# Order of the start-up memsets on the GpSimd queue: the padding column of the transposed embedding table relative to the zeroed GRU state

A Trainium2 kernel in raw Bass, reviewed for correctness before it was run.

## The reference

~~~python
import numpy as np
import jax
import jax.numpy as jnp
def _softmax(x, axis=-1):
    return jax.nn.softmax(x, axis=axis)
def _gelu(x):
    return jax.nn.gelu(x, approximate=True)
def _silu(x):
    return jax.nn.silu(x)
def _sigmoid(x):
    return jax.nn.sigmoid(x)
def _layernorm(x, axis=-1, eps=1e-05):
    m = jnp.mean(x, axis=axis, keepdims=True)
    v = jnp.var(x, axis=axis, keepdims=True)
    return (x - m) / jnp.sqrt(v + eps)
def _scatter_add(tgt, idx, src, axis=0):
    return tgt.at[idx].add(src)
def _segment_sum(src, seg, n):
    return jax.ops.segment_sum(src, seg, n)
kernel_name = 'mk_rec_standalone_d1_rec_r8_c4306e'
def setup_inputs(seed: int=0):
    np.random.seed(seed)
    _w = jnp.asarray
    def _rec_inputs():
        import jax
        import jax.numpy as jnp
        _rk = jax.random.key(seed)
        r_input_ids = jnp.stack([jax.random.randint(jax.random.fold_in(jax.random.fold_in(_rk, 1), 0), (2048,), 106, 99921, jnp.int32), jax.random.randint(jax.random.fold_in(jax.random.fold_in(_rk, 1), 1), (2048,), 89, 99959, jnp.int32), jax.random.randint(jax.random.fold_in(jax.random.fold_in(_rk, 1), 2), (2048,), 2, 99940, jnp.int32), jax.random.randint(jax.random.fold_in(jax.random.fold_in(_rk, 1), 3), (2048,), 316, 99943, jnp.int32), jax.random.randint(jax.random.fold_in(jax.random.fold_in(_rk, 1), 4), (2048,), 169, 99593, jnp.int32), jax.random.randint(jax.random.fold_in(jax.random.fold_in(_rk, 1), 5), (2048,), 329, 99969, jnp.int32), jax.random.randint(jax.random.fold_in(jax.random.fold_in(_rk, 1), 6), (2048,), 114, 12496, jnp.int32), jax.random.randint(jax.random.fold_in(jax.random.fold_in(_rk, 1), 7), (2048,), 50, 99981, jnp.int32), jax.random.randint(jax.random.fold_in(jax.random.fold_in(_rk, 1), 8), (2048,), 92, 99987, jnp.int32), jax.random.randint(jax.random.fold_in(jax.random.fold_in(_rk, 1), 9), (2048,), 300, 99932, jnp.int32), jax.random.randint(jax.random.fold_in(jax.random.fold_in(_rk, 1), 10), (2048,), 24, 99983, jnp.int32), jax.random.randint(jax.random.fold_in(jax.random.fold_in(_rk, 1), 11), (2048,), 217, 99967, jnp.int32), jax.random.randint(jax.random.fold_in(jax.random.fold_in(_rk, 1), 12), (2048,), 96, 99965, jnp.int32), jax.random.randint(jax.random.fold_in(jax.random.fold_in(_rk, 1), 13), (2048,), 27, 99951, jnp.int32), jax.random.randint(jax.random.fold_in(jax.random.fold_in(_rk, 1), 14), (2048,), 333, 99890, jnp.int32), jax.random.randint(jax.random.fold_in(jax.random.fold_in(_rk, 1), 15), (2048,), 233, 99819, jnp.int32), jax.random.randint(jax.random.fold_in(jax.random.fold_in(_rk, 1), 16), (2048,), 104, 99995, jnp.int32), jax.random.randint(jax.random.fold_in(jax.random.fold_in(_rk, 1), 17), (2048,), 49, 99405, jnp.int32), jax.random.randint(jax.random.fold_in(jax.random.fold_in(_rk, 1), 18), (2048,), 173, 99990, jnp.int32), jax.random.randint(jax.random.fold_in(jax.random.fold_in(_rk, 1), 19), (2048,), 68, 99908, jnp.int32), jax.random.randint(jax.random.fold_in(jax.random.fold_in(_rk, 1), 20), (2048,), 58, 12490, jnp.int32), jax.random.randint(jax.random.fold_in(jax.random.fold_in(_rk, 1), 21), (2048,), 25, 99874, jnp.int32), jax.random.randint(jax.random.fold_in(jax.random.fold_in(_rk, 1), 22), (2048,), 14, 99866, jnp.int32), jax.random.randint(jax.random.fold_in(jax.random.fold_in(_rk, 1), 23), (2048,), 97, 99829, jnp.int32), jax.random.randint(jax.random.fold_in(jax.random.fold_in(_rk, 1), 24), (2048,), 185, 99903, jnp.int32), jax.random.randint(jax.random.fold_in(jax.random.fold_in(_rk, 1), 25), (2048,), 142, 99974, jnp.int32), jax.random.randint(jax.random.fold_in(jax.random.fold_in(_rk, 1), 26), (2048,), 64, 99770, jnp.int32), jax.random.randint(jax.random.fold_in(jax.random.fold_in(_rk, 1), 27), (2048,), 32, 99905, jnp.int32), jax.random.randint(jax.random.fold_in(jax.random.fold_in(_rk, 1), 28), (2048,), 89, 12462, jnp.int32), jax.random.randint(jax.random.fold_in(jax.random.fold_in(_rk, 1), 29), (2048,), 35, 99994, jnp.int32), jax.random.randint(jax.random.fold_in(jax.random.fold_in(_rk, 1), 30), (2048,), 203, 99911, jnp.int32), jax.random.randint(jax.random.fold_in(jax.random.fold_in(_rk, 1), 31), (2048,), 3, 99940, jnp.int32), jax.random.randint(jax.random.fold_in(jax.random.fold_in(_rk, 1), 32), (2048,), 15, 99969, jnp.int32), jax.random.randint(jax.random.fold_in(jax.random.fold_in(_rk, 1), 33), (2048,), 565, 99947, jnp.int32), jax.random.randint(jax.random.fold_in(jax.random.fold_in(_rk, 1), 34), (2048,), 221, 99937, jnp.int32), jax.random.randint(jax.random.fold_in(jax.random.fold_in(_rk, 1), 35), (2048,), 48, 99687, jnp.int32), jax.random.randint(jax.random.fold_in(jax.random.fold_in(_rk, 1), 36), (2048,), 85, 99979, jnp.int32), jax.random.randint(jax.random.fold_in(jax.random.fold_in(_rk, 1), 37), (2048,), 12, 12454, jnp.int32), jax.random.randint(jax.random.fold_in(jax.random.fold_in(_rk, 1), 38), (2048,), 37, 12499, jnp.int32), jax.random.randint(jax.random.fold_in(jax.random.fold_in(_rk, 1), 39), (2048,), 113, 99917, jnp.int32), jax.random.randint(jax.random.fold_in(jax.random.fold_in(_rk, 1), 40), (2048,), 6, 12492, jnp.int32), jax.random.randint(jax.random.fold_in(jax.random.fold_in(_rk, 1), 41), (2048,), 81, 99796, jnp.int32), jax.random.randint(jax.random.fold_in(jax.random.fold_in(_rk, 1), 42), (2048,), 37, 99799, jnp.int32), jax.random.randint(jax.random.fold_in(jax.random.fold_in(_rk, 1), 43), (2048,), 18, 99979, jnp.int32), jax.random.randint(jax.random.fold_in(jax.random.fold_in(_rk, 1), 44), (2048,), 146, 99921, jnp.int32), jax.random.randint(jax.random.fold_in(jax.random.fold_in(_rk, 1), 45), (2048,), 19, 12498, jnp.int32), jax.random.randint(jax.random.fold_in(jax.random.fold_in(_rk, 1), 46), (2048,), 67, 99859, jnp.int32), jax.random.randint(jax.random.fold_in(jax.random.fold_in(_rk, 1), 47), (2048,), 88, 12486, jnp.int32), jax.random.randint(jax.random.fold_in(jax.random.fold_in(_rk, 1), 48), (2048,), 199, 99913, jnp.int32), jax.random.randint(jax.random.fold_in(jax.random.fold_in(_rk, 1), 49), (2048,), 60, 99900, jnp.int32)], axis=1)
        r_input_mask = jax.random.randint(jax.random.fold_in(_rk, 2), (2048, 50), 1, 2, jnp.int32)
        return (r_input_ids, r_input_mask)
    r_input_ids, r_input_mask = _rec_inputs()
    def _L0_rec_setup():
        import jax, jax.numpy as jnp
        import numpy as np
        V = 12500
        H = 128
        B = 1024
        T = 50
        def _gru_scan(x, kernel, rec_kernel, bias):
            b_i, b_r = (bias[0], bias[1])
            xp = jnp.einsum('bth,hk->btk', x, kernel) + b_i
            def step(h, xt):
                rec = h @ rec_kernel + b_r
                xz, xr, xh = jnp.split(xt, 3, axis=-1)
                rz, rr, rh = jnp.split(rec, 3, axis=-1)
                z = jax.nn.sigmoid(xz + rz)
                r = jax.nn.sigmoid(xr + rr)
                hh = jnp.tanh(xh + r * rh)
                h_new = z * h + (1.0 - z) * hh
                return (h_new, h_new)
            h0 = jnp.zeros((x.shape[0], rec_kernel.shape[0]), dtype=x.dtype)
            _, hs = jax.lax.scan(step, h0, jnp.swapaxes(xp, 0, 1))
            return jnp.swapaxes(hs, 0, 1)
        key = jax.random.key(seed)
        k1, k2, k3, k4 = jax.random.split(key, 4)
        input_ids = jax.random.randint(k1, (B, T), 0, V + 1, dtype=jnp.int64)
        input_mask = jnp.ones((B, T), dtype=jnp.int64)
        emb_table = jax.random.normal(k2, (V + 1, H), dtype=jnp.float32) * 0.05
        gru_kernel = jax.random.normal(k3, (H, 3 * H), dtype=jnp.float32) * 0.05
        gru_rec_kernel = jax.random.normal(k4, (H, 3 * H), dtype=jnp.float32) * 0.05
        gru_bias = jnp.zeros((2, 3 * H), dtype=jnp.float32)
        return {'input_ids': input_ids, 'input_mask': input_mask, 'emb_table': emb_table, 'gru_kernel': gru_kernel, 'gru_rec_kernel': gru_rec_kernel, 'gru_bias': gru_bias}
    _L0_rec_all = _L0_rec_setup()
    _L0_rec_in = {k: v for k, v in _L0_rec_all.items() if k in ('emb_table', 'gru_kernel', 'gru_rec_kernel', 'gru_bias')}
    del _L0_rec_all
    return {'r_input_ids': r_input_ids, 'r_input_mask': r_input_mask, 'L0_rec_emb_table': _L0_rec_in['emb_table'], 'L0_rec_gru_kernel': _L0_rec_in['gru_kernel'], 'L0_rec_gru_rec_kernel': _L0_rec_in['gru_rec_kernel'], 'L0_rec_gru_bias': _L0_rec_in['gru_bias']}
def reference(r_input_ids, r_input_mask, L0_rec_emb_table, L0_rec_gru_kernel, L0_rec_gru_rec_kernel, L0_rec_gru_bias):
    import jax
    import jax.numpy as jnp
    def _L0_rec_ref(input_ids, input_mask, emb_table, gru_kernel, gru_rec_kernel, gru_bias):
        import jax, jax.numpy as jnp
        import numpy as np
        V = 12500
        H = 128
        B = 1024
        T = 50
        def _gru_scan(x, kernel, rec_kernel, bias):
            b_i, b_r = (bias[0], bias[1])
            xp = jnp.einsum('bth,hk->btk', x, kernel) + b_i
            def step(h, xt):
                rec = h @ rec_kernel + b_r
                xz, xr, xh = jnp.split(xt, 3, axis=-1)
                rz, rr, rh = jnp.split(rec, 3, axis=-1)
                z = jax.nn.sigmoid(xz + rz)
                r = jax.nn.sigmoid(xr + rr)
                hh = jnp.tanh(xh + r * rh)
                h_new = z * h + (1.0 - z) * hh
                return (h_new, h_new)
            h0 = jnp.zeros((x.shape[0], rec_kernel.shape[0]), dtype=x.dtype)
            _, hs = jax.lax.scan(step, h0, jnp.swapaxes(xp, 0, 1))
            return jnp.swapaxes(hs, 0, 1)
        x = emb_table[input_ids]
        hs = _gru_scan(x, gru_kernel, gru_rec_kernel, gru_bias)
        lengths = jnp.sum(input_mask, axis=1).astype(jnp.int32)
        last = jnp.take_along_axis(hs, (lengths - 1)[:, None, None], axis=1)[:, 0]
        logits = last @ emb_table.T
        return logits
    y = _L0_rec_ref(r_input_ids, r_input_mask, L0_rec_emb_table, L0_rec_gru_kernel, L0_rec_gru_rec_kernel, L0_rec_gru_bias)
    return y
_drawn_inputs = setup_inputs
def setup_inputs(seed=0):
    import zlib
    import numpy as np
    out = dict(_drawn_inputs(seed))
    spreads = {'L0_rec_gru_bias': (0.0, 0.1)}
    factors = {}
    for name, (base, spread) in spreads.items():
        noise = np.random.default_rng([zlib.crc32(name.encode()), seed]).standard_normal(out[name].shape)
        drawn = base * np.exp(spread * noise) if base else spread * noise
        out[name] = jnp.asarray(drawn.astype(out[name].dtype))
    for name, factor in factors.items():
        out[name] = (out[name] * factor).astype(out[name].dtype)
    return out
~~~

## The kernel before

This version failed with a data race:

~~~text
RaceCondition: Single-core race (core 0)
READ(embT_hi) without proper synchronization with prior op WRITE(embT_hi) which is Pool instruction #15, but this READ is only synchronized with Pool instructions through #14.
Prior Instruction I-642 :  PL Memset out=[dt.float32@embT_hi_set+12501:[[12502, 128], [1, 1]]] mode=Const constant=0 
Current Instruction I-1530 :  PE Matmult wait:S[s_lo]>=25 out=[dt.float32@x_ps_set:[[1024, 128], [1, 214]]] in=[dt.float32r@embT_hi_set+12288:[[12502, 128], [1, 214]], dt.float32r@state_hi_set:[[2048, 128], [1, 128]]] start_tensor_calc=True stop_tensor_calc=False tile_size=(128, 128) tile_position=(0, 0) 
~~~

~~~python
from contextlib import ExitStack
import concourse.bass as bass
from concourse import mybir
F32 = mybir.dt.float32
F32R = mybir.dt.float32r
I32 = mybir.dt.int32
U32 = mybir.dt.uint32
ALU = mybir.AluOpType
ACT = mybir.ActivationFunctionType
AX = mybir.AxisListType
P = 128
LANE = 512
CHUNK = 512
BANK = 512
BIG = 1.0e30
HUGE = 3.0e38
def gru_logits(nc, ids, mask, emb, w_in, w_rec, bias, out):
    B, T = ids.shape
    V, H = emb.shape
    G = 3 * H
    NT = B // P
    LANES = B // LANE
    TPL = LANE // P
    HALF = LANE // 2
    SETS = 2
    QS = 4
    FULL = V // CHUNK
    REST = V - FULL * CHUNK
    TPC = CHUNK // P
    VP = V + V % 2
    SLOTS = 4
    ROUNDS = FULL // SLOTS
    WHOLE = [(j, P) for j in range(TPC)]
    RAGGED = [(j, min(P, REST - j * P)) for j in range((REST + P - 1) // P)]
    BUFFERS = 8
    UPQ = BUFFERS // QS
    lanes = [(lane, 0, LANE) for lane in range(LANES)]
    half_a, half_b = (3, 0, HALF), (3, HALF, HALF)
    FIRST = [lanes[0], lanes[1], lanes[0], lanes[1]]
    SECOND = [lanes[2], half_a, lanes[2], half_b]
    THIRD = [half_a, half_b, half_a, half_b]
    K2 = T // 2
    K3 = 2 * K2
    K4 = K3 + T // 4
    BLOCKS = QS * K4 + 2
    assert H == P and LANES == 4 and T % 4 == 2 and UPQ == 2
    assert K2 == FULL + 1
    assert FULL % SLOTS == 0 and FULL == 2 * (K4 - K3)
    def tiles_of(blk):
        return blk[2] // P
    def phase_of(k):
        return FIRST if k < K2 else SECOND if k < K3 else THIRD
    def gathers(k, q):
        return sum(16 * tiles_of(phase_of(j)[q]) for j in range(k))
    table = nc.dram_tensor("gate_table", [V + 1, G], F32).ap()
    out_v = out.rearrange("(p n) v -> p n v", n=NT)
    with ExitStack() as ctx:
        def sb(name, shape, dt=F32):
            return ctx.enter_context(nc.sbuf_tensor(name, shape, dt))
        def psum(name, shape):
            return ctx.enter_context(nc.psum_tensor(name, shape, F32))
        def sem(name):
            return ctx.enter_context(nc.semaphore(name))
        ident = sb("ident", [P, P], F32R)
        w_in_sb = sb("w_in_sb", [P, G])
        w_in_hi = sb("w_in_hi", [P, G], F32R)
        w_in_lo = sb("w_in_lo", [P, G], F32R)
        w_rec_sb = sb("w_rec_sb", [P, G])
        w_rec_hi = sb("w_rec_hi", [P, G], F32R)
        w_rec_lo = sb("w_rec_lo", [P, G], F32R)
        bias_sb = sb("bias_sb", [P, 2, 3])
        zr_bias = sb("zr_bias", [P, 2])
        warm = sb("warm", [P, SETS])
        nan_row = sb("nan_row", [P, NT])
        index = sb("index", [P, BLOCKS, TPL], U32)
        index_now = sb("index_now", [P, QS, TPL], U32)
        gathered = sb("gathered", [P, QS, TPL, G], F32R)
        state = sb("state", [P, LANES, LANE])
        state_hi = sb("state_hi", [P, LANES, LANE], F32R)
        state_lo = sb("state_lo", [P, LANES, LANE], F32R)
        gates = sb("gates", [P, 3, SETS, LANE])
        kept = sb("kept", [P, SETS, LANE])
        emb_rows = sb("emb_rows", [P, SLOTS, TPC, H])
        embT_hi = sb("embT_hi", [P, VP], F32R)
        embT_lo = sb("embT_lo", [P, VP], F32R)
        logits = sb("logits", [P, BUFFERS, CHUNK])
        length = sb("length", [P, NT])
        last = sb("last", [P, NT])
        wrap = sb("wrap", [P, NT])
        bad = sb("bad", [P, NT])
        z_sb, r_sb, cand = gates[:, 0], gates[:, 1], gates[:, 2]
        table_rows = gates[:].rearrange("p a b c -> p (a b c)").rearrange("p (k n g) -> p k n g", k=2, n=TPC)
        rowsT_hi = state_hi[:, 2:4]
        rowsT_lo = state_lo[:, 2:4]
        freeze_row = state[0:1, 2, 0:G]
        scratch = logits[:].rearrange("p n v -> p (n v)")
        ids_sb = scratch[:, 0:NT * T].bitcast(I32)
        mask_sb = scratch[:, NT * T:2 * NT * T].bitcast(I32)
        row_f = scratch[:, 2 * NT * T:3 * NT * T]
        flag_f = scratch[:, 3 * NT * T:4 * NT * T]
        t_int = scratch[:, 4 * NT * T:(4 * NT + 1) * T].bitcast(I32)
        t_f32 = scratch[:, (4 * NT + 1) * T:(4 * NT + 2) * T]
        z_ps = psum("z_ps", [P, SETS, BANK])
        r_ps = psum("r_ps", [P, SETS, BANK])
        c_ps = psum("c_ps", [P, SETS, BANK])
        x_ps = psum("x_ps", [P, 2, CHUNK])
        s_ids = sem("s_ids")
        s_w_in = sem("s_w_in")
        s_small = sem("s_small")
        s_zeroed = sem("s_zeroed")
        s_ident = sem("s_ident")
        s_iota = sem("s_iota")
        s_bias = sem("s_bias")
        s_w_in_parts = sem("s_w_in_parts")
        s_w_rec_parts = sem("s_w_rec_parts")
        s_math = sem("s_math")
        s_freeze_row = sem("s_freeze_row")
        s_freeze_out = sem("s_freeze_out")
        s_emb = [sem(f"s_emb{s}") for s in range(SLOTS)]
        s_rowsT_ps = sem("s_rowsT_ps")
        s_rowsT_hi = sem("s_rowsT_hi")
        s_rowsT_lo = sem("s_rowsT_lo")
        s_proj = sem("s_proj")
        s_proj_dve = sem("s_proj_dve")
        s_proj_act = sem("s_proj_act")
        s_table = [sem(f"s_table{k}") for k in range(2)]
        s_index = [sem(f"s_index{q}") for q in range(QS)]
        s_go = sem("s_go")
        s_gather = [sem(f"s_gather{q}") for q in range(QS)]
        s_turned = sem("s_turned")
        s_rec = sem("s_rec")
        s_z_in = sem("s_z_in")
        s_r = sem("s_r")
        s_z = sem("s_z")
        s_scaled = sem("s_scaled")
        s_cand = sem("s_cand")
        s_kept = sem("s_kept")
        s_new = sem("s_new")
        s_start = sem("s_start")
        s_state = sem("s_state")
        s_state_hi = sem("s_state_hi")
        s_state_lo = sem("s_state_lo")
        s_rows = sem("s_rows")
        s_rowsT = sem("s_rowsT")
        s_hi = sem("s_hi")
        s_lo = sem("s_lo")
        s_unit = sem("s_unit")
        s_copied = [sem(f"s_copied{b}") for b in range(2)]
        s_out = [sem(f"s_out{q}") for q in range(QS)]
        s_last = [sem(f"s_last{n}") for n in range(BUFFERS)]
        UNITS2 = 2 * TPL * (FULL + 1)
        UNITS3 = 3 * TPL * (FULL + 1)
        PUTS = [K4 - K2 + (q < 2) for q in range(QS)]
        def emb_chunk(chunk):
            return emb[bass.ds(chunk * CHUNK, CHUNK), :].rearrange("(n p) h -> p n h", p=P)
        def ragged_rows(j, m):
            return slice(FULL * CHUNK + j * P, FULL * CHUNK + j * P + m)
        block = ctx.enter_context(nc.Block())
        @block.sync
        def _(sp):
            sp.dma_start(w_in_sb[:], w_in).then_inc(s_w_in, 16)
            for s in range(SLOTS):
                sp.dma_start(emb_rows[:, s], emb_chunk(s)).then_inc(s_emb[s], 16)
            sp.dma_start(ids_sb, ids.rearrange("(p n) t -> p (n t)", n=NT)).then_inc(s_ids, 16)
            sp.dma_start(mask_sb, mask.rearrange("(p n) t -> p (n t)", n=NT)).then_inc(s_ids, 16)
            sp.dma_start(w_rec_sb[:], w_rec).then_inc(s_small, 16)
            with nc.allow_non_contiguous_dma(reason="768 words of bias, once"):
                for k in range(2):
                    sp.dma_start(bias_sb[:, k, :], bias[k].rearrange("(g p) -> p g", p=P)).then_inc(s_small, 16)
            sp.wait_ge(s_freeze_row, 2)
            sp.dma_start(table[V:V + 1, :], freeze_row).then_inc(s_freeze_out, 16)
            def store_rows(chunk, k):
                sp.wait_ge(s_proj_dve, (chunk + 1) * (TPC // 2))
                sp.wait_ge(s_proj_act, (chunk + 1) * (TPC // 2))
                sp.dma_start(table[bass.ds(chunk * CHUNK, CHUNK), :].rearrange("(n p) g -> p n g", p=P),
                             table_rows[:, k]).then_inc(s_table[k], 16)
            with sp.Fori(0, ROUNDS - 1) as i:
                for s in range(SLOTS):
                    sp.wait_ge(s_rowsT_ps, SLOTS * i + s + 1)
                    sp.dma_start(emb_rows[:, s], emb_chunk(SLOTS * i + (SLOTS + s))).then_inc(s_emb[s], 16)
                    store_rows(SLOTS * i + s, s % 2)
            sp.wait_ge(s_rowsT_ps, FULL - SLOTS + 1)
            for j, m in RAGGED:
                sp.dma_start(emb_rows[0:m, 0, j, :], emb[ragged_rows(j, m), :]).then_inc(s_emb[0], 16)
            for s in range(SLOTS):
                store_rows(FULL - SLOTS + s, s % 2)
            sp.wait_ge(s_proj_dve, FULL * (TPC // 2) + 1)
            sp.wait_ge(s_proj_act, FULL * (TPC // 2) + 1)
            for j, m in RAGGED:
                sp.dma_start(table[ragged_rows(j, m), :], table_rows[0:m, 0, j, :]).then_inc(s_table[0], 16)
            def place_index(k, q, blk, done):
                if done is not None:
                    sp.wait_ge(s_gather[q], done)
                n = tiles_of(blk)
                sp.dma_start(index_now[:, q, 0:n],
                             index[:, bass.ds(QS * k + q, 1), 0:n].rearrange("p a n -> p (a n)")).then_inc(s_index[q], 16)
            def place_next(k0, k, q):
                blk = phase_of(k0)[q]
                place_index(k + 1, q, blk, (k - (k0 - 1)) * (16 * tiles_of(blk)) + gathers(k0, q))
            def put(k, q, n, v0, width):
                for j in range(UPQ):
                    sp.wait_ge(s_copied[j], (k - K2) * QS + q + 1)
                sp.dma_start(out_v[:, n:n + UPQ, bass.ds(v0, width)],
                             logits[:, q * UPQ:(q + 1) * UPQ, 0:width]).then_inc(s_out[q], 16)
            sp.wait_ge(s_math, MATH_STEPS)
            for q in range(QS):
                place_index(0, q, FIRST[q], None)
            sp.wait_ge(s_rowsT_ps, FULL + 1)
            for j, m in RAGGED:
                sp.dma_start(emb_rows[0:m, 0, j, :], emb[ragged_rows(j, m), :]).then_inc(s_rows, 16)
            for q in range(QS):
                place_next(0, 0, q)
            with sp.Fori(1, K2 - 1) as k:
                sp.wait_ge(s_rowsT, k)
                sp.dma_start(emb_rows[:, 0], emb_chunk(k - 1)).then_inc(s_rows, 16)
                for q in range(QS):
                    place_next(0, k, q)
            sp.wait_ge(s_rowsT, K2 - 1)
            sp.dma_start(emb_rows[:, 0], emb_chunk(K2 - 2)).then_inc(s_rows, 16)
            for q in range(QS):
                place_index(K2, q, SECOND[q], gathers(K2, q))
            for q in range(QS):
                place_next(K2, K2, q)
                put(K2, q, q * UPQ, FULL * CHUNK, REST)
            with sp.Fori(1, K3 - K2 - 1) as i:
                for q in range(QS):
                    place_next(K2, i + K2, q)
                    put(i + K2, q, q * UPQ, (i - 1) * CHUNK, CHUNK)
            for q in range(QS):
                place_index(K3, q, THIRD[q], gathers(K3, q))
                put(K3 - 1, q, q * UPQ, (K3 - K2 - 2) * CHUNK, CHUNK)
            with sp.Fori(0, K4 - K3 - 1) as i:
                for q in range(QS):
                    place_next(K3, i + K3, q)
                    put(i + K3, q, 2 * TPL + (q % 2) * UPQ, (2 * i + q // 2) * CHUNK, CHUNK)
            for q in range(QS):
                if q < 2:
                    place_next(K3, K4 - 1, q)
                put(K4 - 1, q, 2 * TPL + (q % 2) * UPQ, (FULL - 2 + q // 2) * CHUNK, CHUNK)
            for q in range(2):
                put(K4, q, 2 * TPL + q * UPQ, FULL * CHUNK, REST)
            def put_last(i, u, v0, width):
                n = (u + UNITS3) % BUFFERS
                tile = 3 * TPL + u % TPL
                sp.wait_ge(s_copied[u % 2], i * (BUFFERS // 2) + (UNITS3 + u) // 2 + 1)
                sp.dma_start(out_v[:, tile:tile + 1, bass.ds(v0, width)], logits[:, n:n + 1, 0:width]).then_inc(s_last[n], 16)
            with sp.Fori(0, FULL // 2) as i:
                for u in range(BUFFERS):
                    put_last(i, u, (2 * i + u // TPL) * CHUNK, CHUNK)
            for u in range(TPL):
                put_last(FULL // 2, u, FULL * CHUNK, REST)
            for q in range(QS):
                sp.wait_ge(s_out[q], 16 * PUTS[q])
            for n in range(BUFFERS):
                more = (n - UNITS3) % BUFFERS < TPL
                sp.wait_ge(s_last[n], 16 * (FULL // 2 + more))
        @block.gpsimd
        def _(pool):
            nc.gpsimd.memset(ident[:].bitcast(F32), 0.0).then_inc(s_zeroed, 1)
            nc.gpsimd.iota(t_int, pattern=[[1, T]], base=0, channel_multiplier=0).then_inc(s_iota, 1)
            pool.wait_ge(s_zeroed, 1)
            nc.gpsimd.affine_select(out=ident[:], in_=ident[:].bitcast(F32), compare_op=ALU.not_equal, fill=1.0, base=0,
                                    pattern=[[-1, P]], channel_multiplier=1).then_inc(s_ident, 1)
            for lane in range(2):
                nc.gpsimd.memset(state[:, lane], 0.0)
                nc.gpsimd.memset(state_hi[:, lane].bitcast(F32), 0.0)
                nc.gpsimd.memset(state_lo[:, lane].bitcast(F32), 0.0).then_inc(s_start, 1)
            if VP > V:
                nc.gpsimd.memset(embT_hi[:, V:VP].bitcast(F32), 0.0)
                nc.gpsimd.memset(embT_lo[:, V:VP].bitcast(F32), 0.0)
            pool.wait_ge(s_table[0], 16 * (FULL // 2 + len(RAGGED)))
            pool.wait_ge(s_table[1], 16 * (FULL // 2))
            pool.wait_ge(s_freeze_out, 16)
            def gather(k, q, blk, first=False):
                if not first:
                    pool.wait_ge(s_turned, (k - 1) * QS + q + 1)
                pool.wait_ge(s_index[q], 16 * (k + 1))
                pool.sem_inc(s_go, 1)
                for n in range(tiles_of(blk)):
                    nc.gpsimd.indirect_dma_start(
                        gathered[:, q, n, :].bitcast(F32), None, table,
                        bass.IndirectOffsetOnAxis(ap=index_now[:, q, n:n + 1], axis=0)).then_inc(s_gather[q], 16)
            for q in range(QS):
                gather(0, q, FIRST[q], first=True)
            with pool.Fori(1, K2) as k:
                for q in range(QS):
                    gather(k, q, FIRST[q])
            with pool.Fori(K2, K3) as k:
                for q in range(QS):
                    gather(k, q, SECOND[q])
            with pool.Fori(K3, K4) as k:
                for q in range(QS):
                    gather(k, q, THIRD[q])
            for q in range(2):
                gather(K4, q, THIRD[q])
        @block.tensor
        def _(pe):
            pe.wait_ge(s_ident, 1)
            def turn_rows(bank, slot, tiles):
                for j, m in tiles:
                    turned = nc.tensor.transpose(x_ps[:, bank, j * P:j * P + m], emb_rows[0:m, slot, j, :],
                                                 ident[0:m, 0:m].bitcast(F32))
                return turned
            def transpose_rows(c, s, landed, tiles=WHOLE, first=False):
                pe.wait_ge(s_emb[s], 16 * landed)
                if not first:
                    pe.wait_ge(s_rowsT_lo, c - 1)
                turn_rows(s % 2, s, tiles).then_inc(s_rowsT_ps, 1)
            def project(c, k, tiles=WHOLE, first=False):
                pe.wait_ge(s_rowsT_lo, c + 1)
                for j, m in tiles:
                    if not first:
                        pe.wait_ge((s_proj_dve, s_proj_act)[j % 2], c * (TPC // 2) + j // 2 - 1)
                    bank = (z_ps, r_ps)[j // 2][0:m, j % 2, 0:G]
                    high = rowsT_hi[:, k, j * P:j * P + m]
                    low = rowsT_lo[:, k, j * P:j * P + m]
                    nc.tensor.matmul(bank, high, w_in_hi[:], start=True, stop=False)
                    nc.tensor.matmul(bank, high, w_in_lo[:], start=False, stop=False)
                    nc.tensor.matmul(bank, low, w_in_hi[:], start=False, stop=True).then_inc(s_proj, 1)
            transpose_rows(0, 0, 1, first=True)
            transpose_rows(1, 1, 1, first=True)
            pe.wait_ge(s_w_in_parts, 2)
            project(0, 0, first=True)
            for s in range(1, SLOTS):
                transpose_rows(s + 1, (s + 1) % SLOTS, 1 + (s + 1) // SLOTS)
                project(s, s % 2)
            with pe.Fori(1, ROUNDS - 1) as i:
                for s in range(SLOTS):
                    transpose_rows(SLOTS * i + (s + 1), (s + 1) % SLOTS, i + (1 + (s + 1) // SLOTS))
                    project(SLOTS * i + s, s % 2)
            for s in range(SLOTS - 1):
                transpose_rows(FULL - SLOTS + s + 1, s + 1, ROUNDS)
                project(FULL - SLOTS + s, s % 2)
            transpose_rows(FULL, 0, ROUNDS + len(RAGGED), tiles=RAGGED)
            project(FULL - 1, 1)
            project(FULL, 0, tiles=RAGGED)
            pe.wait_ge(s_w_rec_parts, 2)
            def add_rows(bank, blk, q, gate, first):
                for n in range(tiles_of(blk)):
                    turned = nc.tensor.matmul(bank[:, n * P:(n + 1) * P].bitcast(F32R), gathered[:, q, n, gate * H:(gate + 1) * H],
                                              ident[:], is_transpose=True, start=(first and n == 0), stop=True,
                                              skip_group_check=True)
                return turned
            def add_high(bank, high, gate, first):
                cols = slice(gate * H, (gate + 1) * H)
                nc.tensor.matmul(bank, w_rec_hi[:, cols], high, start=first, stop=True, skip_group_check=True)
                return nc.tensor.matmul(bank, w_rec_lo[:, cols], high, start=False, stop=True, skip_group_check=True)
            def add_low(bank, low, gate):
                return nc.tensor.matmul(bank, w_rec_hi[:, gate * H:(gate + 1) * H], low, start=False, stop=True,
                                        skip_group_check=True)
            def step(k, q, blk, done, meanwhile=(), start=False, started=None):
                g = k * QS + q
                lane, c0, width = blk
                high = state_hi[:, lane, c0:c0 + width]
                low = state_lo[:, lane, c0:c0 + width]
                z_bank, r_bank, c_bank = (t[:, q % SETS, 0:width] for t in (z_ps, r_ps, c_ps))
                pe.wait_ge(s_gather[q], done)
                pe.wait_ge(s_z, g + 1)
                add_rows(r_bank, blk, q, 1, True)
                if started is not None:
                    pe.wait_ge(s_start, started)
                if not start:
                    pe.wait_ge(s_state_hi, g + 1 - SETS)
                add_high(r_bank, high, 1, False)
                add_high(c_bank, high, 2, True)
                if not start:
                    pe.wait_ge(s_state_lo, g + 1 - SETS)
                add_low(r_bank, low, 1).then_inc(s_rec, 1)
                add_low(c_bank, low, 2).then_inc(s_rec, 1)
                add_rows(z_bank, blk, q, 0, True)
                add_high(z_bank, high, 0, False)
                add_low(z_bank, low, 0).then_inc(s_z_in, 1)
                for work in meanwhile:
                    work()
                pe.wait_ge(s_scaled, g + 1)
                add_rows(c_bank, blk, q, 2, False).then_inc(s_turned, 1)
            def landed(k0, k, q):
                return (k - (k0 - 1)) * (16 * tiles_of(phase_of(k0)[q])) + gathers(k0, q)
            def vocabulary(n, copied, tiles):
                def work():
                    pe.wait_ge(s_rows, n)
                    if copied is not None:
                        pe.wait_ge(s_lo, copied)
                    turn_rows(0, 0, tiles).then_inc(s_rowsT, 1)
                return work
            def unit(tile, copies, parity, v0, width, bank):
                if copies is None:
                    pe.wait_ge(s_lo, FULL + 1)
                else:
                    pe.wait_ge(s_copied[parity], copies)
                even = width + width % 2
                lane, n = tile // TPL, tile % TPL
                high = state_hi[:, lane, n * P:(n + 1) * P]
                low = state_lo[:, lane, n * P:(n + 1) * P]
                nc.tensor.matmul(bank[:, 0:even], high, embT_hi[:, bass.ds(v0, even)], start=True, stop=False)
                nc.tensor.matmul(bank[:, 0:even], high, embT_lo[:, bass.ds(v0, even)], start=False, stop=False)
                nc.tensor.matmul(bank[:, 0:even], low, embT_hi[:, bass.ds(v0, even)],
                                 start=False, stop=True).then_inc(s_unit, 1)
            def units(k, q, tile, v0, width, first=False):
                def work():
                    for j in range(UPQ):
                        unit(tile + j, None if first else (k - K2) * QS + q, j, v0, width, x_ps[:, j])
                return [work]
            for q in range(QS):
                step(0, q, FIRST[q], landed(0, 0, q), [vocabulary(16 * len(RAGGED), None, RAGGED)] if q == 0 else (),
                     start=(q < SETS), started=2)
            with pe.Fori(1, K2) as k:
                for q in range(QS):
                    step(k, q, FIRST[q], landed(0, k, q),
                         [vocabulary(16 * k + 16 * len(RAGGED), k, WHOLE)] if q == 0 else ())
            for q in range(QS):
                step(K2, q, SECOND[q], landed(K2, K2, q), units(K2, q, q * UPQ, FULL * CHUNK, REST, first=(q == 0)),
                     started=4)
            with pe.Fori(1, K3 - K2) as i:
                for q in range(QS):
                    step(i + K2, q, SECOND[q], landed(K2, i + K2, q), units(i + K2, q, q * UPQ, (i - 1) * CHUNK, CHUNK))
            with pe.Fori(0, K4 - K3) as i:
                for q in range(QS):
                    step(i + K3, q, THIRD[q], landed(K3, i + K3, q),
                         units(i + K3, q, 2 * TPL + (q % 2) * UPQ, (2 * i + q // 2) * CHUNK, CHUNK))
            for q in range(2):
                step(K4, q, THIRD[q], landed(K3, K4, q), units(K4, q, 2 * TPL + q * UPQ, FULL * CHUNK, REST))
            def last_units(i, v0, count, width, first=False):
                for u in range(count):
                    if first and u == 0:
                        pe.wait_ge(s_state_lo, BLOCKS - 1)
                    if first and u == 2:
                        pe.wait_ge(s_state_lo, BLOCKS)
                    back = 0 if first and u < 2 else 1
                    unit(3 * TPL + u % TPL, i * (BUFFERS // 2) + (UNITS3 // 2 + u // 2 - back), u % 2,
                         v0 + u // TPL * CHUNK, width, (x_ps, z_ps)[u % 4 // 2][:, u % 2])
            last_units(0, 0, BUFFERS, CHUNK, first=True)
            with pe.Fori(1, FULL // 2) as i:
                last_units(i, 2 * i * CHUNK, BUFFERS, CHUNK)
            last_units(FULL // 2, FULL * CHUNK, TPL, REST)
        def last_unit(i, u):
            tile = 3 * TPL + u % TPL
            return ((x_ps, z_ps)[u % 4 // 2][:, u % 2], (u + UNITS3) % BUFFERS, nan_row[:, tile:tile + 1])
        @block.scalar
        def _(act):
            def table_high(c, k, first=False):
                act.wait_ge(s_rowsT_ps, c + 1)
                if not first:
                    act.wait_ge(s_proj, (c - 1) * TPC)
                nc.scalar.copy(rowsT_hi[:, k], x_ps[:, k]).then_inc(s_rowsT_hi, 1)
            def table_tiles(c, k, stored, tiles=TPC, width=CHUNK):
                for j in range(1, tiles, 2):
                    act.wait_ge(s_proj, c * TPC + j + 1)
                    if stored is not None and j == 1:
                        act.wait_ge(s_table[k], 16 * stored)
                    m = min(P, width - j * P)
                    nc.scalar.copy(table_rows[0:m, k, j, :], (z_ps, r_ps)[j // 2][0:m, 1, 0:G]).then_inc(s_proj_act, 1)
            table_high(0, 0, first=True)
            table_high(1, 1, first=True)
            table_tiles(0, 0, None)
            table_high(2, 0)
            table_tiles(1, 1, None)
            with act.Fori(1, FULL // 2) as i:
                table_high(2 * i + 1, 1)
                table_tiles(2 * i, 0, i)
                table_high(2 * i + 2, 0)
                table_tiles(2 * i + 1, 1, i)
            table_tiles(FULL, 0, FULL // 2, tiles=len(RAGGED), width=REST)
            act.wait_ge(s_bias, 1)
            for b in range(SETS):
                nc.scalar.activation(warm[:, b:b + 1], zr_bias[:, b:b + 1], ACT.Sigmoid).then_inc(s_z, 1)
            def gate(k, q, blk, meanwhile=None):
                g = k * QS + q
                b, width = q % SETS, blk[2]
                act.wait_ge(s_rec, 2 * g + 1)
                nc.scalar.activation(r_sb[:, b, 0:width], r_ps[:, b, 0:width], ACT.Sigmoid, bias=zr_bias[:, 1:2]).then_inc(s_r, 1)
                act.wait_ge(s_z_in, g + 1)
                nc.scalar.activation(z_sb[:, b, 0:width], z_ps[:, b, 0:width], ACT.Sigmoid, bias=zr_bias[:, 0:1]).then_inc(s_z, 1)
                if meanwhile is not None:
                    meanwhile()
                act.wait_ge(s_turned, g + 1)
                nc.scalar.activation(cand[:, b, 0:width], c_ps[:, b, 0:width], ACT.Tanh, bias=bias_sb[:, 0, 2:3]).then_inc(s_cand, 1)
            def high_part(n, v0, width):
                def work():
                    act.wait_ge(s_rowsT, n)
                    nc.scalar.copy(embT_hi[:, bass.ds(v0, width)], x_ps[:, 0, 0:width]).then_inc(s_hi, 1)
                return work
            def copy_units(k, q, tile, width, first=False):
                def work():
                    for j in range(UPQ):
                        act.wait_ge(s_unit, (k - K2) * (QS * UPQ) + q * UPQ + j + 1)
                        if not first:
                            act.wait_ge(s_out[q], 16 * (k - K2))
                        nc.scalar.activation(logits[:, q * UPQ + j, 0:width], x_ps[:, j, 0:width], ACT.Identity,
                                             bias=nan_row[:, tile + j:tile + j + 1]).then_inc(s_copied[j], 1)
                return work
            for q in range(QS):
                gate(0, q, FIRST[q], high_part(1, FULL * CHUNK, REST) if q == 0 else None)
            with act.Fori(1, K2) as k:
                for q in range(QS):
                    gate(k, q, FIRST[q], high_part(k + 1, (k - 1) * CHUNK, CHUNK) if q == 0 else None)
            for q in range(QS):
                gate(K2, q, SECOND[q], copy_units(K2, q, q * UPQ, REST, first=True))
            with act.Fori(K2 + 1, K3) as k:
                for q in range(QS):
                    gate(k, q, SECOND[q], copy_units(k, q, q * UPQ, CHUNK))
            with act.Fori(K3, K4) as k:
                for q in range(QS):
                    gate(k, q, THIRD[q], copy_units(k, q, 2 * TPL + (q % 2) * UPQ, CHUNK))
            for q in range(2):
                gate(K4, q, THIRD[q], copy_units(K4, q, 2 * TPL + q * UPQ, REST))
            def copy_last(i, u, width, first=False):
                bank, n, nan = last_unit(i, u)
                act.wait_ge(s_unit, i * BUFFERS + (UNITS3 + u + 1))
                if first:
                    act.wait_ge(s_out[n // UPQ], 16 * PUTS[n // UPQ])
                else:
                    act.wait_ge(s_last[n], 16 * i)
                nc.scalar.activation(logits[:, n, 0:width], bank[:, 0:width], ACT.Identity, bias=nan).then_inc(s_copied[0], 1)
            for u in range(0, BUFFERS, 2):
                copy_last(0, u, CHUNK, first=True)
            with act.Fori(1, FULL // 2) as i:
                for u in range(0, BUFFERS, 2):
                    copy_last(i, u, CHUNK)
            for u in range(0, TPL, 2):
                copy_last(FULL // 2, u, REST)
        @block.vector
        def _(dve):
            nc.vector.memset(freeze_row[:, 0:H], BIG).then_inc(s_freeze_row, 1)
            nc.vector.memset(freeze_row[:, H:G], 0.0).then_inc(s_freeze_row, 1)
            def split(high, low, whole, s_parts):
                nc.vector.tensor_copy(high, whole).then_inc(s_parts, 1)
                dve.wait_ge(s_parts, 1)
                nc.vector.tensor_tensor(low, whole, high.bitcast(F32), ALU.subtract).then_inc(s_parts, 1)
            dve.wait_ge(s_w_in, 16)
            split(w_in_hi[:], w_in_lo[:], w_in_sb[:], s_w_in_parts)
            def table_low(c, k):
                dve.wait_ge(s_rowsT_hi, c + 1)
                nc.vector.tensor_tensor(rowsT_lo[:, k], x_ps[:, k], rowsT_hi[:, k].bitcast(F32), ALU.subtract).then_inc(s_rowsT_lo, 1)
            def table_tiles(c, k, stored, tiles=TPC, width=CHUNK):
                for j in range(0, tiles, 2):
                    dve.wait_ge(s_proj, c * TPC + j + 1)
                    if stored is not None and j == 0:
                        dve.wait_ge(s_table[k], 16 * stored)
                    m = min(P, width - j * P)
                    nc.vector.tensor_copy(table_rows[0:m, k, j, :], (z_ps, r_ps)[j // 2][0:m, 0, 0:G]).then_inc(s_proj_dve, 1)
            table_low(0, 0)
            table_low(1, 1)
            table_tiles(0, 0, None)
            table_low(2, 0)
            table_tiles(1, 1, None)
            dve.wait_ge(s_small, 16 * 3)
            nc.vector.tensor_tensor(zr_bias[:], bias_sb[:, 0, 0:2], bias_sb[:, 1, 0:2], ALU.add).then_inc(s_bias, 1)
            split(w_rec_hi[:], w_rec_lo[:], w_rec_sb[:], s_w_rec_parts)
            def indices():
                steps = [0]
                def chained(ins):
                    steps[0] += 1
                    ins.then_inc(s_math, 1)
                    dve.wait_ge(s_math, steps[0])
                dve.wait_ge(s_ids, 32)
                dve.wait_ge(s_iota, 1)
                chained(nc.vector.tensor_reduce(length[:], mask_sb.rearrange("p (n t) -> p n t", t=T), AX.X, ALU.add))
                chained(nc.vector.tensor_scalar(length[:], length[:], -1.0, None, ALU.add))
                chained(nc.vector.tensor_scalar(wrap[:], length[:], 0.0, float(T), ALU.is_lt, ALU.mult))
                chained(nc.vector.tensor_tensor(last[:], length[:], wrap[:], ALU.add))
                chained(nc.vector.tensor_scalar(bad[:], last[:], 0.0, None, ALU.is_lt))
                chained(nc.vector.tensor_scalar(wrap[:], last[:], float(T - 1), None, ALU.is_gt))
                chained(nc.vector.tensor_tensor(bad[:], bad[:], wrap[:], ALU.add))
                chained(nc.vector.tensor_scalar(bad[:], bad[:], HUGE, HUGE, ALU.mult, ALU.mult))
                chained(nc.vector.tensor_tensor(nan_row[:], bad[:], bad[:], ALU.subtract))
                chained(nc.vector.tensor_copy(row_f, ids_sb))
                chained(nc.vector.tensor_scalar(flag_f, row_f, 0.0, float(V), ALU.is_lt, ALU.mult))
                chained(nc.vector.tensor_tensor(row_f, row_f, flag_f, ALU.add))
                chained(nc.vector.tensor_scalar(row_f, row_f, 0.0, float(V - 1), ALU.max, ALU.min))
                chained(nc.vector.tensor_copy(t_f32, t_int))
                chained(nc.vector.tensor_tensor(flag_f.rearrange("p (n t) -> p n t", t=T),
                                        t_f32.rearrange("p (a t) -> p a t", a=1).to_broadcast([P, NT, T]),
                                        last[:].rearrange("p (n a) -> p n a", a=1).to_broadcast([P, NT, T]), ALU.is_gt))
                def place(rows, n0, n1, t0, t1):
                    flags, numbers = (x.rearrange("p (n t) -> p n t", t=T)[:, n0:n1, t0:t1] for x in (flag_f, row_f))
                    chained(nc.vector.scalar_tensor_tensor(out=rows, in0=flags, scalar=float(V), in1=numbers,
                                                   op0=ALU.mult, op1=ALU.max))
                for lane in range(3):
                    blocks = index[:, 0:QS * K2] if lane < 2 else index[:, QS * K2:QS * K3]
                    place(blocks.rearrange("p (t b) n -> p b n t", b=2)[:, lane % 2], lane * TPL, (lane + 1) * TPL, 0, T)
                second = index[:, QS * K2:QS * K3].rearrange("p (t b) n -> p b n t", b=4)
                third = index[:, QS * K3:BLOCKS].rearrange("p (t b) n -> p b n t", b=2)
                for half in range(2):
                    n0 = 3 * TPL + half * (TPL // 2)
                    n1 = n0 + TPL // 2
                    place(second[:, 2 * half + 1, 0:TPL // 2], n0, n1, 0, K3 - K2)
                    place(third[:, half, 0:TPL // 2], n0, n1, K3 - K2, T)
                assert steps[0] == MATH_STEPS
            indices()
            with dve.Fori(1, FULL // 2) as i:
                table_low(2 * i + 1, 1)
                table_tiles(2 * i, 0, i)
                table_low(2 * i + 2, 0)
                table_tiles(2 * i + 1, 1, i)
            table_tiles(FULL, 0, FULL // 2, tiles=len(RAGGED), width=REST)
            def low_state(g, blk):
                lane, c0, width = blk
                cols = slice(c0, c0 + width)
                dve.wait_ge(s_state_hi, g + 1)
                nc.vector.tensor_tensor(state_lo[:, lane, cols], state[:, lane, cols], state_hi[:, lane, cols].bitcast(F32),
                                        ALU.subtract).then_inc(s_state_lo, 1)
            def update(k, q, blk, behind, meanwhile=None):
                g = k * QS + q
                b = q % SETS
                lane, c0, width = blk
                h = state[:, lane, c0:c0 + width]
                z, r, new, kept_b, c_bank = (t[:, b, 0:width] for t in (z_sb, r_sb, cand, kept, c_ps))
                dve.wait_ge(s_rec, 2 * g + 2)
                dve.wait_ge(s_r, g + 1)
                nc.vector.scalar_tensor_tensor(out=c_bank, in0=c_bank, scalar=bias_sb[:, 1, 2:3], in1=r,
                                               op0=ALU.add, op1=ALU.mult).then_inc(s_scaled, 1)
                if behind is not None:
                    low_state(g - 1, behind)
                dve.wait_ge(s_z, g + 1 + SETS)
                nc.vector.tensor_tensor(kept_b, z, h, ALU.mult).then_inc(s_kept, 1)
                if meanwhile is not None:
                    meanwhile()
                dve.wait_ge(s_cand, g + 1)
                nc.vector.scalar_tensor_tensor(out=new, in0=z, scalar=-1.0, in1=new, op0=ALU.add, op1=ALU.mult).then_inc(s_new, 1)
                dve.wait_ge(s_kept, g + 1)
                dve.wait_ge(s_new, g + 1)
                nc.vector.tensor_tensor(h, kept_b, new, ALU.subtract).then_inc(s_state, 1)
                dve.wait_ge(s_state, g + 1)
                nc.vector.tensor_copy(state_hi[:, lane, c0:c0 + width], h).then_inc(s_state_hi, 1)
            def low_part(n, v0, width):
                def work():
                    dve.wait_ge(s_hi, n)
                    nc.vector.tensor_tensor(embT_lo[:, bass.ds(v0, width)], x_ps[:, 0, 0:width],
                                            embT_hi[:, bass.ds(v0, width)].bitcast(F32), ALU.subtract).then_inc(s_lo, 1)
                return work
            for q in range(QS):
                update(0, q, FIRST[q], FIRST[q - 1] if q else None, low_part(1, FULL * CHUNK, REST) if q == 0 else None)
            for lane in range(2, 4):
                nc.vector.memset(state[:, lane], 0.0)
                nc.vector.memset(state_hi[:, lane].bitcast(F32), 0.0)
                nc.vector.memset(state_lo[:, lane].bitcast(F32), 0.0).then_inc(s_start, 1)
            with dve.Fori(1, K2) as k:
                for q in range(QS):
                    update(k, q, FIRST[q], FIRST[q - 1], low_part(k + 1, (k - 1) * CHUNK, CHUNK) if q == 0 else None)
            for q in range(QS):
                update(K2, q, SECOND[q], SECOND[q - 1] if q else FIRST[QS - 1])
            with dve.Fori(K2 + 1, K3) as k:
                for q in range(QS):
                    update(k, q, SECOND[q], SECOND[q - 1])
            with dve.Fori(K3, K4) as k:
                for q in range(QS):
                    update(k, q, THIRD[q], THIRD[q - 1])
            for q in range(2):
                update(K4, q, THIRD[q], THIRD[q - 1])
            low_state(BLOCKS - 1, THIRD[1])
            def copy_last(i, u, width, first=False):
                bank, n, nan = last_unit(i, u)
                dve.wait_ge(s_unit, i * BUFFERS + (UNITS3 + u + 1))
                if first:
                    dve.wait_ge(s_out[n // UPQ], 16 * PUTS[n // UPQ])
                else:
                    dve.wait_ge(s_last[n], 16 * i)
                nc.vector.tensor_scalar(logits[:, n, 0:width], bank[:, 0:width], nan, None, ALU.add).then_inc(s_copied[1], 1)
            for u in range(1, BUFFERS, 2):
                copy_last(0, u, CHUNK, first=True)
            with dve.Fori(1, FULL // 2) as i:
                for u in range(1, BUFFERS, 2):
                    copy_last(i, u, CHUNK)
            for u in range(1, TPL, 2):
                copy_last(FULL // 2, u, REST)
MATH_STEPS = 15 + 3 + 4
_INS = ['r_input_ids', 'r_input_mask', 'L0_rec_emb_table', 'L0_rec_gru_kernel', 'L0_rec_gru_rec_kernel',
        'L0_rec_gru_bias']
def kernel(**inputs):
    import numpy as _np
    import concourse.bacc as _bacc
    from concourse import mybir as _mybir
    from concourse.bass_utils import run_bass_kernel_spmd as _run
    nc = _bacc.Bacc("TRN2", target_bir_lowering=False, num_devices=1)
    arrays, args = {}, []
    for name in _INS:
        a = _np.ascontiguousarray(inputs[name])
        arrays[f"in_{name}_dram"] = a
        args.append(nc.dram_tensor(f"in_{name}_dram", a.shape, _mybir.dt.from_np(a.dtype), kind="ExternalInput").ap())
    shape = (inputs['r_input_ids'].shape[0], inputs['L0_rec_emb_table'].shape[0])
    args.append(nc.dram_tensor("out_0_dram", shape, F32, kind="ExternalOutput").ap())
    gru_logits(nc, *args)
    r = _run(nc, [arrays], core_ids=[0])
    return r.results[0]["out_0_dram"]
~~~

## The change

The vocabulary has 12501 rows, so the last logits matmul is 213 columns wide and is widened to 214 for the fp32r path. The extra column of `embT_hi` and `embT_lo` is zeroed once by GpSimd. The change issues these two memsets before the state memsets, so that the existing `s_start` increment on the last `state_lo` memset also publishes the padding to TensorE without a new semaphore.

~~~diff
--- before.py
+++ after.py
@@ -260,15 +260,15 @@
             nc.gpsimd.iota(t_int, pattern=[[1, T]], base=0, channel_multiplier=0).then_inc(s_iota, 1)
             pool.wait_ge(s_zeroed, 1)
             nc.gpsimd.affine_select(out=ident[:], in_=ident[:].bitcast(F32), compare_op=ALU.not_equal, fill=1.0, base=0,
                                     pattern=[[-1, P]], channel_multiplier=1).then_inc(s_ident, 1)
+            if VP > V:
+                nc.gpsimd.memset(embT_hi[:, V:VP].bitcast(F32), 0.0)
+                nc.gpsimd.memset(embT_lo[:, V:VP].bitcast(F32), 0.0)
             for lane in range(2):
                 nc.gpsimd.memset(state[:, lane], 0.0)
                 nc.gpsimd.memset(state_hi[:, lane].bitcast(F32), 0.0)
                 nc.gpsimd.memset(state_lo[:, lane].bitcast(F32), 0.0).then_inc(s_start, 1)
-            if VP > V:
-                nc.gpsimd.memset(embT_hi[:, V:VP].bitcast(F32), 0.0)
-                nc.gpsimd.memset(embT_lo[:, V:VP].bitcast(F32), 0.0)
             pool.wait_ge(s_table[0], 16 * (FULL // 2 + len(RAGGED)))
             pool.wait_ge(s_table[1], 16 * (FULL // 2))
             pool.wait_ge(s_freeze_out, 16)
             def gather(k, q, blk, first=False):
~~~

## The check

The check is the build for the chip, then a run in the instruction-level simulator with its race detector on. The run must end, and the outputs must be finite and agree with the reference within bounds. The ways it can end:

A. it passes
B. a data race: two accesses to the same memory (SBUF, PSUM or DRAM) that nothing orders, a PSUM bank conflict among them
C. a semaphore race: a wait that different increments can meet, or an increment or clear that is not ordered with a wait and can change what the wait sees
D. deadlock or hang: instructions wait on each other for ever, whether the build finds the cycle, the simulator stops, or the run times out
E. NaN or inf turns up in an output or on the way
F. wrong values: finite, but they differ from the reference by more than the check allows
G. a read of memory that was never written or still holds another tile's data, or an access out of bounds
H. the build refuses the kernel: no space, an operand or instruction that the hardware rules do not allow, or a check of the builder such as low-precision accumulation
I. the chip stops the program with an error

## The review, before the run

**The reported race.** With V = 12501: FULL = 24, REST = 213, VP = 12502. The first unit reads `embT_hi[:, 12288:12502]`. Column 12501 is written only by the Pool memset, because ACT's `high_part` stops at 12500. The old message says PE was synchronized through Pool #14, the last `state_lo` memset, and the padding memset was #15. Both padding memsets now stand before that one. PE passes `pe.wait_ge(s_start, started)` with 2 in `step(0, 0, ...)`, long before any unit. The `embT_lo` padding is covered in the same way.

**`s_start` has two producers.** Pool gives 2 increments and DVE gives 2 more after `update(0, 3)`. That update needs `s_rec` from step 3, and PE sends it after its wait for 2. DVE therefore cannot satisfy the wait early. Step K2 waits for 4.

The earlier run stopped at the first unit, so everything after it is the unproven part.

**Units in phases two and three.**
- Block m = (k-25)*4+q waits `s_copied[j] >= m` before it rewrites `x_ps[:, j]`. ACT adds one to each parity per block. Block 0 waits `s_lo >= 25`, and `low_part` gives 1 + 24.
- At g = 100 PE has `s_state_hi` and `s_state_lo` >= 99, so update 98 (lane 0, final) is visible. Lane 1 is read from g = 102, which waits for 101. Lane 2 ends at g = 198 and is read from g = 200, which waits for 199.
- `logits` pairs are rewritten after `s_out[q] >= 16*(k-K2)`, so one store per q is in flight. The first overwrite of `scratch` follows DVE's index work through `s_scaled`, PE and `s_turned`.
- Unit count: 8 + 24*8 + 12*8 + 4 = 300 = UNITS3, or 150 per parity. `PUTS` = 38, 38, 37, 37 matches the stores.

**Last lane.**
- Tiles 12 and 13 wait `s_state_lo >= 249`; tiles 14 and 15 wait for 250. These match g = 248 and g = 249.
- `z_ps` is reused at u = 2. Its last ACT readers are gates 248 and 249. `low_state(249)` follows DVE's `s_z >= 252`, so the wait for 250 covers both.
- Copy waits for parity 0: u = 0 needs 150, u = 4 needs 151 (copy of u = 0), u = 6 needs 152 (copy of u = 2). At i = 1, u = 0 needs 153 (copy of u = 4). The tail needs 197 of 198 at u = 0.
- `s_copied[1]` passes from ACT to DVE. DVE's first increment needs unit 302, which PE issues after seeing ACT's 150, so the increments are ordered.
- Buffer n = (u+4)%8. The first use waits for the full count of `s_out[n // UPQ]`, later uses for `s_last[n] >= 16*i`. The final waits are 12 stores, plus one for n = 4..7.

**Deadlock.** SP places the index for k+1 before `put(k, q)`. Each put waits only for ACT's copies in that same block, and such a copy waits for PE's unit, which needs the gather and index of block k, and for the previous put for its q. No cycle was found.

**Indices and gathers.** `MATH_STEPS` is 22 and 22 chained operations exist. Index placement runs to K4 for q < 2. `landed` and `gathers` agree at K2 and K3. `behind` is half_b at K3 and K4, as it should be.

**PSUM and numerics.** The tensors fill exactly eight banks, and concurrent readers use different banks. `c_bank` is opened with `start=True`, rescaled by DVE, then added to by fp32r transposes with `start=False`. The Trainium skill's "PSUM — Partial Sum Buffer" says DVE writes leave the written bits alone, so the addition lands on the scaled data. The gate algebra, both biases and the hi/lo products match the reference. Ids are clamped to V-1. The mask is all ones, so `nan_row` is 0.

**Least trusted place.** The accumulating four-byte transpose into `c_bank` deserves the least trust, since no output has been compared yet. Next come the interleaved stores to `out_v`, which are disjoint only by exact pattern.

A 0.83, B 0.05, C 0.02, D 0.02, E 0.01, F 0.04, G 0.01, H 0.01, I 0.01.

Forecast: A

## The result

The version passed the check.

## Why

**The padding column decides the pair.** The two versions differ only in where two Pool memsets stand, and the earlier one failed on the bytes that one of them writes. Its message names the write `embT_hi_set+12501`, Pool instruction #15, and a PE matmul that reads 214 columns from 12288. PE was synchronized "only … through #14".

That matmul is the first unit. It carries the wait `s_lo >= 25`, which is `pe.wait_ge(s_lo, FULL + 1)` with FULL = 24. `s_lo` is raised by DVE, and DVE's `low_part` waits for ACT's `high_part`. ACT and DVE write `embT_hi` and `embT_lo` only up to column 12500, so this wait says nothing about Pool's column 12501.

What orders the column now is `pe.wait_ge(s_start, started)` with `started=2` in the first step. The second `s_start` increment hangs on the lane 1 `state_lo` memset. Both padding memsets stand before it on the Pool queue, so the increment covers them. DVE's two `s_start` increments cannot satisfy this wait early. They follow `update(0, 3)`, which needs `s_rec` from a PE step issued after the wait.

**The gathers did not help the old version.** Its gathers also followed the padding memsets on the Pool queue, and PE waited on `s_gather[q]` in every step before the first unit. The detector still counted PE as synchronized only through #14. A DMA's completion was therefore not taken to publish a memset issued earlier on the same queue.

**Small slips.** With one padding memset left behind the lane loop, that tensor's column would race as before. Without the memsets, the 214-wide read would meet bytes never written. Neither was run in this form.

**Candidate bank.** `add_high(c_bank, high, 2, True)` at block g needs the tanh of block g-2 to be finished. The earlier `s_z` wait does not give that, since ACT runs the tanh after the z gate. `pe.wait_ge(s_state_hi, g + 1 - SETS)` does, because `update` waits for `s_cand` before it writes `state_hi`. The previous step's `pe.wait_ge(s_scaled, g + 1)` gives it as well, because DVE scales block g-1 after that same `s_cand` wait in its program order.

**Scaled candidate.** DVE rewrites `c_bank` in place, then `add_rows(c_bank, blk, q, 2, False)` adds the gathered rows. With True there, the first transpose would clear the bank's bits and the scaled product would be overwritten (not run).

**Memory shared between phases.** `table_rows` lies in `gates`, `rowsT_hi` and `rowsT_lo` lie in the state splits, and `freeze_row` lies in lane 2 of `state`. The table phase also uses `z_ps` and `r_ps`. Pool gathers only after all table stores and `s_freeze_out`, and the stores wait for `s_proj_dve` and `s_proj_act`. PE's `s_gather` wait therefore puts the whole table phase before the first step.

**Last lane.** Units 2 and 3 enter `z_ps` after `s_state_lo >= 250`. `low_state(249)` follows DVE's `s_z >= 252`, so both last z gates have been read.

**Not settled.** One pass confirms these orders together. No run isolates any of them except the padding.

## On a chip

The Trainium skill's "GPSIMD Engine Reference" says an instruction's semaphore waits for all eight cores, while consecutive Pool instructions do not synchronize the cores with one another. That one increment publishes several earlier memsets rests on each core keeping queue order, and no chip run is shown. The "PSUM — Partial Sum Buffer" page says that 1- and 2-byte transposes never accumulate, but it does not state that a four-byte one adds on trn2, so `add_rows(c_bank, blk, q, 2, False)` is also open on a chip.

## The review in hindsight

The forecast was right. The deciding step was "Both padding memsets now stand before that one", joined to the `started=2` wait and to the check that DVE's `s_start` increments cannot come early. It then treated everything after the first unit as unproven and counted that part out: 300 units, 150 copies per parity, and the `s_copied[1]` handover from ACT to DVE.

There are gaps in the coverage. The review never shows what separates the table phase from the GRU steps, although `gates`, two lanes of the state splits, `z_ps` and `r_ps` are used by both. That "concurrent readers use different banks" is stated without a line. The reuse of `c_bank` two blocks later, which the `s_z` wait does not cover, is not worked out. All three hold in the code. The earlier run had also gone past the table phase and the first 25 trips before its report, with no report from them.

## What to carry to other kernels

When a race report names a write that no semaphore publishes, look for an increment on the same queue that the reader already waits for. Moving the write ahead of it may publish the write; check that no other producer of that semaphore can satisfy the wait first, and that on a chip the increment also implies that the earlier write has landed. Do not count on a later DMA from the same queue to publish an earlier memset: the race shown here was reported although the reader had waited on such DMAs. Padding columns need their own check, because the semaphores of the main data need not say anything about a different writer.
